# A change to a kernel

A Trainium2 kernel in raw Bass. Each change is traced through the code before it is run; then its result is given, and at the end why.

## The inputs

The reference program's inputs, by name, type and shape:

~~~text
x: float32 [8, 100, 256]
ctx_512: float32 [8, 361, 128]
L0_attn_Wk: float32 [256, 256]
L0_attn_bk: float32 [256]
L0_attn_Wv: float32 [256, 1024]
L0_attn_bv: float32 [1024]
L0_attn_Wf: float32 [1024, 256]
L0_attn_bf: float32 [256]
L0_xattn_Wq: float32 [256, 256]
L0_xattn_bq: float32 [256]
L0_xattn_Wk: float32 [128, 256]
L0_xattn_bk: float32 [256]
L0_xattn_Wv: float32 [128, 256]
L0_xattn_bv: float32 [256]
L0_ffn_W_shared: float32 [256, 256]
L0_ffn_b_shared: float32 [256]
L0_ffn_W_experts: float32 [8, 256, 256]
L0_ffn_b_experts: float32 [8, 256]
L0_ffn_W_router: float32 [8, 256]
L0_ffn_b_router: float32 [8]
L1_attn_w_qkv: float32 [768, 256]
L1_attn_w_proj: float32 [256, 256]
L1_attn_b_proj: float32 [256]
L1_xattn_Wq: float32 [256, 256]
L1_xattn_bq: float32 [256]
L1_xattn_Wk: float32 [128, 256]
L1_xattn_bk: float32 [256]
L1_xattn_Wv: float32 [128, 256]
L1_xattn_bv: float32 [256]
L1_xattn_Wo: float32 [256, 256]
L1_xattn_bo: float32 [256]
L1_ffn_centroids: float32 [8, 256]
L1_ffn_routing_bias: float32 [8]
L1_ffn_Wfc_r: float32 [8, 1024, 256]
L1_ffn_Wproj_r: float32 [8, 256, 1024]
L1_ffn_Wfc_sh: float32 [2, 1024, 256]
L1_ffn_Wproj_sh: float32 [2, 256, 1024]
L2_attn_w_qkv: float32 [256, 768]
L2_attn_b_qkv: float32 [768]
L2_attn_w_proj: float32 [256, 256]
L2_attn_b_proj: float32 [256]
L2_xattn_Wq: float32 [256, 1024]
L2_xattn_Wk: float32 [128, 1024]
L2_xattn_Wv: float32 [128, 1024]
L2_xattn_Wo: float32 [1024, 256]
L2_xattn_bo: float32 [256]
L2_ffn_w1_w: float32 [1024, 256]
L2_ffn_w1_s: float32 [1024]
L2_ffn_w2_w: float32 [1024, 256]
L2_ffn_w2_s: float32 [1024]
L2_ffn_h1_w: float32 [1024, 1024]
L2_ffn_h1_s: float32 [1024]
L2_ffn_h2_w: float32 [1024, 1024]
L2_ffn_h2_s: float32 [1024]
L2_ffn_w3_w: float32 [256, 1024]
L2_ffn_w3_s: float32 [256]
L3_attn_Wq: float32 [256, 256]
L3_attn_Wk: float32 [256, 64]
L3_attn_Wv: float32 [256, 64]
L3_attn_Wo: float32 [256, 256]
L3_xattn_Wq: float32 [256, 256]
L3_xattn_Wkv: float32 [512, 128]
L3_xattn_Wo: float32 [256, 256]
L3_ffn_gru_w_ih: float32 [3072, 256]
L3_ffn_gru_w_hh: float32 [3072, 1024]
L3_ffn_expr_w: float32 [1024, 256]
L3_ffn_ctx_w: float32 [1024, 256]
L3_ffn_ctx_b: float32 [1024]
L3_ffn_gate_w: float32 [8, 512, 256]
L3_ffn_up_w: float32 [8, 512, 256]
L3_ffn_down_w: float32 [8, 256, 512]
L3_ffn_shared_gate_w: float32 [512, 256]
L3_ffn_shared_up_w: float32 [512, 256]
L3_ffn_shared_down_w: float32 [256, 512]
~~~

## The kernel

This version passes the check below. Parts that the changes do not touch are left out, as marked.

~~~python
from contextlib import ExitStack, contextmanager
import numpy as np
import concourse.bass as bass
from concourse import mybir
F32 = mybir.dt.float32
I32 = mybir.dt.int32
ACT = mybir.ActivationFunctionType
ALU = mybir.AluOpType
AX = mybir.AxisListType.X
B, S, D, E = 8, 100, 256, 8
T = B * S
P = 128
C = D // P
# ... lines 14 to 18 left out
F1, E1 = 1024, 10
F2 = 1024
F3, E3 = 512, 9
G, ED = 1024, 128
HALF = T // 2
# ... lines 24 to 34 left out
WA, WA_N = packing(
# ... lines 36 to 51 left out
AT_WORK = 21500
AT_PAIRS = 15300
AT_FW2 = 27900
AT_PJ3 = 31996
AT_FW = 34300
# ... lines 57 to 63 left out
MASKED_TILES = dict(causal=2, wide=0, first=2, whole=0, mixture=0, turned=0, cross=0, band=2)
SCALED = dict(causal=0, wide=8, first=0, whole=0, mixture=0, turned=1, cross=0, band=0)
PEAKS = dict(causal=0, wide=8, first=0, whole=1, mixture=0, turned=1, cross=0, band=0)
WA_USED = WA["r_a_bv"][0]
# ... lines 68 to 75 stand in the diff
        self.before, self.now = dict(d_evac=2, a_evac=2), {}
        self.lap, self.per, self.parity = None, {}, {"d": 0, "a": 0}
    def add(self, key, n=1):
        self.now[key] = self.now.get(key, 0) + n
        return self.now[key]
    def got(self, key):
        return self.now.get(key, 0)
    def value(self, key, n):
        value = self.before.get(key, 0) + n
        assert value > 0, (key, value)
        if self.lap is not None and self.per.get(key, 0):
            return self.lap * self.per[key] + value
        return value
    def wait(self, key, n):
        self.eng.wait_ge(self.sems[key], self.value(key, n))
    def next(self, key, n=1):
        self.wait(key, self.add(key, n))
    @contextmanager
    def laps(self, laps, per):
        for key, n in self.now.items():
            self.before[key] = self.before.get(key, 0) + n
        self.now, self.per = {}, per
        with self.eng.Fori(0, laps) as lap:
            self.lap = lap
            yield lap
        wrong = {key: n for key, n in self.now.items() if per.get(key) != n}
        assert not wrong, (wrong, self.now)
        for key, n in per.items():
            self.before[key] = self.before.get(key, 0) + laps * n
        self.now, self.lap, self.per = {}, None, {}
def build(nc, dram, out):
    with ExitStack() as ctx:
        def sb(name, shape):
            return ctx.enter_context(nc.sbuf_tensor(name, shape, F32))
        def scratch(name, shape):
            return nc.dram_tensor(name, shape, F32, kind="Internal").ap()
        X = sb("X", [S, B * D])
        XN = sb("XN", [S, B * D])
        XNT = sb("XNT", [P, C, T])
        const = sb("const_sb", [P, CONST_N])
# ... lines 116 to 123 stand in the diff
        cent = sb("cent", [P, C * E])
        kone = sb("kone", [P, 1])
        causalT = sb("causalT", [S, S])
        peak = sb("peak", [S, 8])
# ... lines 128 to 133 left out
        pair_rows = scratch("pair_rows", (PAIR_TILES * P, D))
        pair_outs = scratch("pair_outs", (PAIR_TILES * P, D))
# ... lines 136 to 145 left out
        h0T = arena[:, AT_WORK:AT_WORK + 6400].rearrange("p (f t) -> p f t", f=8)
# ... lines 147 to 152 left out
        w3 = arena[:, 4096:6144].rearrange("p (f d) -> p f d", f=8)
        w3s = arena[:, 6144:6400]
# ... lines 155 to 162 stand in the diff
            a = arena[:, at_:at_ + n_]
            return a if len(dims) == 1 else a.rearrange("p (%s) -> p %s" % (" ".join(names_), " ".join(names_)), **dict(zip(names_[:-1], dims)))
# ... lines 165 to 170 stand in the diff
        pair_h = block_of(AT_PAIRS + 1280, 2, 8, P)
        pair_y = block_of(AT_PAIRS + 3328, 2, D)
# ... lines 173 to 182 left out
        rows_i = arena[0:S, at_sort + 444:at_sort + 460].bitcast(I32)
# ... lines 184 to 186 left out
        pair_back = arena[0:S, AT_W12:AT_W12 + 16 * D].rearrange("p (b k d) -> p b k d", b=B, k=2)
# ... lines 188 to 219 left out
        h3 = arena[:, 8192:8192 + 3200].rearrange("p (f t) -> p f t", f=4)
        silu3 = arena[:, 12288:12288 + 800].rearrange("p (r t) -> p r t", r=2)
# ... lines 222 to 296 left out
        names = (
            "d_full", "d_evac", "a_full", "a_evac",
            "xn", "root_in", "root_out", "gate_d", "gate_e", "turn0", "turn1", "v_step", "a_step", "silu", "phase", "raw",
            "gates0", "gates1", "pre", "rz_done", "n_in", "n_done", "h_new", "h_turned", "xw0", "xw1", "l_x0", "l_x1", "l_whh",
            "pen_in", "R_used", "zeroed",
# ... lines 302 to 308 stand in the diff
            "o_turn", "l_out")
        sem = {name: ctx.enter_context(nc.semaphore(name)) for name in names}
        block = ctx.enter_context(nc.Block())
# ... lines 312 to 317 stand in the diff
            n = own
            for p, kinds in KINDS.items():
                if p == ph:
                    return n + sum(table[kinds[m // B]] for m in range(i))
# ... lines 322 to 351 left out
        def _(pe):
            n = Count(pe, sem)
            def open_unit(ring):
                n.wait(ring + "_evac", n.got(ring + "_evac") - 1)
                bank = RING[ring] + n.parity[ring]
                n.parity[ring] ^= 1
                return banks[:, bank, :], n.add(ring + "_evac")
            def evacuated(ring, unit=None):
                n.wait(ring + "_evac", n.got(ring + "_evac") if unit is None else unit)
            def full(ring, last):
                last.then_inc(sem[ring + "_full"], 1)
                n.add(ring + "_full")
# ... lines 364 to 378 left out
            def wait(name, value):
                if passed.get(name, 0) < value:
                    pe.wait_ge(sem[name], value)
                    passed[name] = value
            opened, ring, held = [0, 0], [1], []
# ... lines 384 to 392 left out
            def need(*key):
                _, _, evac, value = unit_of(key)
# ... lines 395 to 688 left out
            def wide_step(ph, i, r, e):
# ... lines 690 to 722 left out
                if 0 <= p - 1 < 8 * B:
# ... lines 724 to 730 left out
                    for c, (lo, hi) in enumerate(EXACT):
                        for jj in range(2):
                            head = 2 * u + jj
                            last = nc.tensor.matmul(wide_out[0][64 * jj:64 * jj + 64, columns_of(u % 4)],
                                                    vW[0:hi - lo, j % 2, c, 64 * head:64 * head + 64],
                                                    pTw[0:hi - lo, (p - 1) % 2, jj, columns_of(c)], start=c == 0, stop=c == KC - 1,
                                                    skip_group_check=True)
# ... lines 738 to 741 left out
            def stream(ph):
# ... lines 743 to 794 left out
                wait("t_free", before(TILES_OF, ph, items_of(ph)))
                wait("sc_free", before(ROUNDS, ph, items_of(ph)))
                for e in range(2):
                    wait("m_evac%d" % e, opened[e])
# ... lines 799 to 810 left out
            def all_features(ring, parts, half):
                u, k = open_unit(ring)
                for i, (w, x) in enumerate(parts):
                    last = nc.tensor.matmul(u[:, 0:HALF], w, x[:, half * HALF:(half + 1) * HALF],
                                            start=i == 0, stop=i == len(parts) - 1)
                full(ring, last)
                return k
            def down(hid, w, chunks):
                for b in range(B):
                    tokens("d", [(hid[:, f, b * S:(b + 1) * S], w[:, f, :]) for f in range(chunks)], D)
# ... lines 821 to 830 left out
            def features(w, units):
# ... lines 832 to 839 stand in the diff
                    later = u[0:S, (b + 1) * E:B * E].rearrange("p (b e) -> p b e", e=E)
                    nc.tensor.matmul(later, ones[0:S, 0:S], chosen[:, b, :].unsqueeze(1).to_broadcast([S, B - 1 - b, E]),
                                     start=False, stop=b == B - 2, skip_group_check=True)
                for b in range(B):
# ... lines 844 to 859 stand in the diff
                        f = 4 * half + q
                        for kk in range(C):
# ... lines 862 to 902 stand in the diff
            pe.wait_ge(sem["l_w2"], 48)
            for f in range(8):
                for half in range(2):
                    all_features("a", [(w1[:, kk, f * P:(f + 1) * P], XNT[:, kk, :]) for kk in range(C)], half)
# ... lines 907 to 925 left out
            def input_gates(i):
                rows = min(P, T - i * P)
                for q in range(6):
                    ring = "ad"[q % 2]
# ... lines 930 to 951 left out
            def gates(i, c, blocks, opens=False):
# ... lines 953 to 959 left out
            with pe.Fori(0, S // 2) as t:
                for i in range(2):
# ... lines 962 to 965 left out
                    gates(i, 0, (4, 5, 6, 7)).then_inc(sem["gates0"], 1)
                    gates(i, 1, (2, 3))
                    gates(i, 1, (4, 5, 6, 7)).then_inc(sem["gates1"], 1)
            pe.wait_ge(sem["l_ew"], 16)
            pe.wait_ge(sem["h_turned"], 2 * S + 2)
            for b in range(B):
                for j in range(2):
                    tokens("a", [(XNT[:, kk, b * S:(b + 1) * S], ew[:, kk, 512 * j:512 * j + 512]) for kk in range(C)], 512)
# ... lines 974 to 989 stand in the diff
            def take():
                n.next("a_full")
                bank = RING["a"] + n.parity["a"]
                n.parity["a"] ^= 1
                n.add("a_evac")
                return banks[:, bank, :]
            def evac(dst, rows, cols, func=ACT.Copy, scale=1.0):
                nc.scalar.activation(dst, like(dst, take()[0:rows, 0:cols]), func, scale=scale).then_inc(sem["a_evac"], 1)
            def taken(*key):
                u, full_, evac_, value = unit_of(key)
                act.wait_ge(sem[full_], value)
# ... lines 1001 to 1174 left out
            def features(units):
                for i in units:
                    evac(h0T[:, i // 2, i % 2 * HALF:i % 2 * HALF + HALF], P, HALF, ACT.Gelu)
            features(range(16))
            n.wait("gate_d", n.add("gate_d"))
            nc.scalar.activation(small[:, 12, :, 0], small[:, 11, :, 0], ACT.Exp).then_inc(sem["gate_e"], 1)
# ... lines 1181 to 1191 left out
            gated = n.got("d_evac")
            for f in range(8):
                for half in range(2):
                    if 2 * f + half >= 2:
                        n.wait("d_evac", gated + 2 * f + half - 1)
                    u = take()
                    nc.scalar.activation(silu2[:, half, :], u[:, 0:HALF], ACT.Silu, scale=s2[:, 0, f:f + 1]
                                         ).then_inc(sem["a_evac"], 1)
            for i in range(16):
                dst = h1T if i < 8 else h0T
                for half in range(2):
                    u = take()
                    nc.scalar.activation(dst[:, i % 8, half * HALF:(half + 1) * HALF], u[:, 0:HALF], ACT.Gelu,
                                         scale=s2[:, 2 + i // 8, i % 8:i % 8 + 1]).then_inc(sem["a_evac"], 1)
# ... lines 1206 to 1226 left out
            for b in range(B):
                if b:
                    act.wait_ge(sem["R_used"], b)
                for j in range(2):
                    evac(ex[:, 512 * j:512 * j + 512], S, 512)
# ... lines 1232 to 1246 stand in the diff
            steps = [0]
            def step(ins):
                steps[0] += 1
                ins.then_inc(sem["v_step"], 1)
                dve.wait_ge(sem["v_step"], steps[0])
# ... lines 1252 to 1258 left out
            def laps(count, per):
                dve.sem_clear(sem["v_step"])
                steps[0] = 0
                with n.laps(count, per) as lap:
                    yield lap
                    settle()
                    dve.sem_clear(sem["v_step"])
                    steps[0] = 0
            def take():
                n.next("d_full")
                bank = RING["d"] + n.parity["d"]
                n.parity["d"] ^= 1
                n.add("d_evac")
                return banks[:, bank, :]
            def emptied(last):
                last.then_inc(sem["d_evac"], 1)
            def own():
                n.wait("d_evac", n.got("d_evac"))
            def kernel_rows(u, chunks, width=S):
                return u[:, 0:chunks * width].rearrange("p (k s) -> p k s", k=chunks)
            def evac(dst, rows, cols):
                emptied(nc.vector.tensor_copy(dst, like(dst, take()[0:rows, 0:cols])))
# ... lines 1281 to 1292 left out
            def pick_two(nb, value, score):
# ... lines 1294 to 1308 left out
            def shares(nb):
                t = lambda i: small[:, i, 0:nb, :]
                col = lambda i: small[:, i, 0:nb, 0:1]
                nc.vector.tensor_tensor(col(11), col(10), col(7), ALU.subtract).then_inc(sem["gate_d"], 1)
                n.add("gate_d")
                n.next("gate_e")
                step(nc.vector.tensor_scalar(col(2), col(12), 1.0, None, ALU.add))
                step(nc.vector.reciprocal(col(5), col(2)))
                step(nc.vector.tensor_tensor(col(7), col(12), col(5), ALU.mult))
            def top_two(nb, value, score, gate, ready):
                t = lambda i: small[:, i, 0:nb, :]
                col = lambda i: small[:, i, 0:nb, 0:1]
                wide_ = lambda a: a.to_broadcast([S, nb, E])
                pick_two(nb, value, score)
                shares(nb)
                step(nc.vector.tensor_tensor(t(3), t(8), wide_(col(5)), ALU.mult))
                step(nc.vector.tensor_tensor(t(4), t(9), wide_(col(7)), ALU.mult))
                ready(nc.vector.tensor_tensor(gate, t(3), t(4), ALU.add))
            def taken(*key):
                u, full_, evac_, value = unit_of(key)
                dve.wait_ge(sem[full_], value)
                return u, evac_
            def emptied_now(last, *key):
                _, _, evac_, value = unit_of(key)
# ... lines 1333 to 1414 left out
            def divided(ph, i):
                kind, oT = kind_of(ph, i), mem[ph]["oT"]
                if kind == "whole":
                    u, _ = taken(ph, "pv", i)
                    xs = X[:, (i % B) * D:(i % B + 1) * D]
# ... lines 1420 to 1426 left out
            def add_out(ph, i):
                u, _ = taken(ph, "out", i)
                xs = X[:, (i % B) * D:(i % B + 1) * D]
# ... lines 1430 to 1442 left out
            def expert_pair(ph, i, j):
                b = i % B
                xs = X[:, b * D:(b + 1) * D]
# ... lines 1446 to 1463 left out
            def wide_step(ph, i, r, e):
# ... lines 1465 to 1485 left out
                if 0 <= p + 8 < 8 * B and v_ < 6:
                    c, half = v_ // 2, v_ % 2
                    u_, evac_ = taken(ph, "vW", j, v_)
# ... lines 1489 to 1541 left out
            nc.vector.memset(stats[:, :, :], 0.0).then_inc(sem["d_evac"], 2)
            nc.vector.memset(small[:, :, :, :], 0.0).then_inc(sem["a_evac"], 2)
# ... lines 1544 to 1553 left out
            def norm_all():
# ... lines 1555 to 1564 left out
                last.then_inc(sem["xn"], 1)
                n.next("xn")
# ... lines 1567 to 1578 stand in the diff
                nc.vector.tensor_tensor(below, rank.unsqueeze(1).to_broadcast([S, E, E]), rank.unsqueeze(2).to_broadcast([S, E, E]), ALU.is_gt)
                nc.vector.tensor_scalar(steps_of, rank, float(P), -float(P), ALU.mult, ALU.add)
                for k in range(3):
                    last = nc.vector.tensor_scalar(tile_no[:, k * E:k * E + E], rank[0:1], -1.0, float(E * (k + 1)), ALU.mult, ALU.add)
                step(last)
            def pairs_chosen():
                nc.vector.tensor_tensor(chosen, small[:, 8], small[:, 9], ALU.add).then_inc(sem["picked"], 1)
            def pairs_placed():
# ... lines 1587 to 1601 left out
                nc.vector.tensor_copy(rows_i, rows_f.rearrange("p k b -> p (k b)")).then_inc(sem["placed"], 1)
# ... lines 1603 to 1607 left out
                nc.vector.tensor_copy(tiles_i, tiles_f).then_inc(sem["tiles_known"], 1)
            def shared_rows(then=None):
                for b in range(B):
                    xs = X[:, b * D:(b + 1) * D]
                    emptied(nc.vector.tensor_tensor(xs, xs, take()[0:S, 0:D], ALU.add))
                    if then is not None:
# ... lines 1614 to 1637 stand in the diff
                            last = nc.vector.scalar_tensor_tensor(xs, pair_back[:, b, k, :], small[:, 5 + 2 * k, b, 0:1], xs, ALU.mult, ALU.add)
                        step(last)
            phase_over()
# ... lines 1641 to 1648 left out
            n.wait("d_evac", n.got("d_evac"))
            signal("raw")
            dve.wait_ge(sem["raw"], 2)
            pick_two(B, small[:, 0], small[:, 1])
            pairs_chosen()
# ... lines 1654 to 1661 stand in the diff
            dve.wait_ge(sem["l_wb"], 16 * 4)
            stream("B")
            phase_over()
# ... lines 1665 to 1673 left out
            for b in range(B):
                xs = X[:, b * D:(b + 1) * D]
# ... lines 1676 to 1684 left out
            n.wait("a_evac", n.got("a_evac"))
# ... lines 1686 to 1707 left out
            with dve.Fori(0, S // 2) as t:
                for i in range(2):
                    for c in range(2):
# ... lines 1711 to 1713 left out
                        dve.wait_ge(sem["gates%d" % c], 2 * t + i + 1)
# ... lines 1715 to 1731 left out
                dve.sem_clear(sem["v_step"])
# ... lines 1733 to 1738 stand in the diff
                step(nc.vector.tensor_tensor(prod, rb, rb, ALU.mult))
# ... lines 1740 to 1745 left out
                n.wait("a_evac", n.add("a_evac", 2))
# ... lines 1747 to 1781 left out
            emptied(nc.vector.tensor_scalar(pen[:, 9:10], take()[0:S, 0:1], 1.0 / T, 1.0, ALU.mult, ALU.add))
# ... lines 1783 to 1801 stand in the diff
            def step(ins):
                steps[0] += 1
                ins.then_inc(sem["g_step"], 1)
                pool.wait_ge(sem["g_step"], steps[0])
# ... lines 1806 to 1818 left out
            def presets(ph):
                step(nc.gpsimd.memset(mem[ph]["vX"], 0.0))
                step(nc.gpsimd.memset(mem[ph]["tops"], 0.0))
                for u in range(2):
# ... lines 1823 to 1828 stand in the diff
            presets("A")
# ... lines 1830 to 1832 left out
            for g in range(2):
                norm_group("A", 0, g)
                pool.wait_ge(sem["ln"], g + 1)
                for b in range(4 * g, 4 * g + 4):
                    xs = X[:, b * D:(b + 1) * D]
# ... lines 1838 to 1846 left out
            pool.wait_ge(sem["phase"], 1)
# ... lines 1848 to 1858 stand in the diff
            pool.wait_ge(sem["l_wb"], 16 * 4)
# ... lines 1860 to 1872 stand in the diff
            for g in range(2):
                norm_group("C", 0, g)
            pool.wait_ge(sem["set_open"], 1)
            presets("C")
            step(nc.gpsimd.memset(vS.rearrange("p b (j e) -> p (b j) e", j=4)[:, :, HD:], 1.0))
# ... lines 1878 to 1883 stand in the diff
                sp.dma_start(dst, dram[name]).then_inc(sem[s], n)
            load(const[:, :], "const", "l_const")
            sp.dma_start(X[:, :].rearrange("s (b d) -> s b d", b=B), dram["x"].rearrange("b s d -> s b d")).then_inc(sem["l_x"], 16)
            n = Count(sp, sem)
            first_end = WA["x_wq"][0]
            sp.dma_start(arena[:, 0:first_end], dram["WA"][:, 0:first_end]).then_inc(sem["l_wa0"], 16)
            def row_of(name):
                at_, n_ = WA[name]
                return dram["WA"][0:1, at_:at_ + n_]
            f_at, f_n = WA["f_b"]
            for b in range(4):
                sp.dma_start(f_b4[32 * b:32 * b + 9, :], dram["WA"][0:9, f_at:f_at + f_n]).then_inc(sem["l_small"], 16)
# ... lines 1896 to 1904 left out
            sp.dma_start(arena[:, first_end:WA_USED], dram["WA"][:, first_end:WA_USED]).then_inc(sem["l_wa"], 16)
# ... lines 1906 to 1908 left out
            sp.dma_start(cent[:, :], dram["centroids"]).then_inc(sem["l_rb"], 16)
            sp.dma_start(rbias[:, :], dram["routing_bias"].partition_broadcast(S)).then_inc(sem["l_rb"], 16)
            turned_rows = turned.rearrange("b (c p s) -> b p c s", c=C, p=P)
            turned_back = turned.rearrange("b (s d) -> b s d", s=S)
            for b in range(B):
                _, _, evac_, value = unit_of(("A", "pv", 3 * B + b))
                sp.wait_ge(sem[evac_], value)
                sp.dma_start(turned_rows[b], XNT[:, :, columns_of(b)]).then_inc(sem["o_turn"], 16)
                sp.wait_ge(sem["o_turn"], 16 * b + 16)
                if b >= 2:
                    _, full_, _, value = unit_of(("A", "oR", 3 * B + b - 2))
                    sp.wait_ge(sem[full_], value)
                sp.dma_start(XN[:, b * D:(b + 1) * D], turned_back[b]).then_inc(sem["turn%d" % (b % 2)], 16)
            fcs = dram["fc"].rearrange("(e p) n -> e p n", e=E1)
            pjs = dram["pj"].rearrange("(e p) n -> e p n", e=E1)
            words = lambda at_, n_: arena[:, at_:at_ + n_]
            sp.wait_ge(sem["phase"], 1)
            sp.dma_start(words(up_at[1], 2048), fcs[E]).then_inc(sem["l_shared"], 16)
            sp.wait_ge(sem["l_shared"], 16)
            sp.dma_start(words(down_at[1], 2048), pjs[E]).then_inc(sem["l_shared"], 16)
            sp.wait_ge(sem["zero_set"], 1)
            sp.dma_start(pair_rows.rearrange("(t p) d -> p t d", p=P), pair_y[:, 0].unsqueeze(1).to_broadcast([P, PAIR_TILES, D])
                         ).then_inc(sem["l_zero"], 16)
            sp.dma_start(arena[:, 0:WB_USED], dram["WB"][:, 0:WB_USED]).then_inc(sem["l_wb"], 16)
# ... lines 1933 to 1936 left out
            sp.dma_start(mem["B"]["ctx"], ctx_rows).then_inc(sem["l_ctxs"], 16)
            sp.wait_ge(sem["l_wb"], 48)
# ... lines 1939 to 1982 stand in the diff
            sp.wait_ge(sem["phase"], 3)
            load(arena[:, 6400:6432], "s2", "l_w2")
            load(arena[:, 4096:6144], "w3", "l_w3")
            sp.dma_start(w3s[0:S, :], dram["w3s"].partition_broadcast(S)).then_inc(sem["l_w3"], 16)
            def load_last_pair():
                load(arena[:, AT_WC:AT_WC + WC_N], "WC", "l_wc")
                sp.dma_start(mem["C"]["ctx"], ctx_rows).then_inc(sem["l_ctxs"], 16)
# ... lines 1990 to 2001 left out
            for i in range(16):
                if i >= 4:
                    sp.wait_ge(sem["a_evac"], MARK["slots"][i - 4])
# ... lines 2005 to 2007 left out
            sp.wait_ge(sem["phase"], 4)
# ... lines 2009 to 2018 left out
            for i in range(TILES):
                rows = min(P, T - i * P)
                sp.wait_ge(sem["a_evac"], MARK["xw"]["a_evac"] + 3 * i + 3)
                sp.wait_ge(sem["d_evac"], MARK["xw"]["d_evac"] + 3 * i + 3 + (i > 0))
# ... lines 2023 to 2047 left out
            sp.wait_ge(sem["l_h1"], 64 * (S // 2 + 1))
            for b in range(B):
# ... lines 2050 to 2066 stand in the diff
def pad_heads(w):
    w = w.reshape(-1, H, HD)
# ... lines 2069 to 2098 left out
def layouts(a):
# ... lines 2100 to 2142 left out
    return dict(
        const=pack(CONST, CONST_N, constants()), x=a["x"], ctxT=context.reshape(B * CTX, NKP),
        WA=pack(WA, WA_N, wa), WB=pack(WB, WB_N, wb), WC=pack(WC, WC_N, wc),
# ... lines 2146 to 2153 left out
        dn=stack(list(t("down_w")) + [t("shared_down_w")]))
def kernel(**inputs):
# ... lines 2156 to 2159 left out
    dram = {name: nc.dram_tensor(name, m.shape, F32, kind="ExternalInput").ap() for name, m in arrays.items()}
# ... lines 2161 to 2163 left out
~~~

## The check

Each version is built for the chip and then run in the instruction-level simulator with its race detector on. The run must end, and the outputs must be finite and agree with the reference within bounds. A version can fail by a data race, a semaphore race, a deadlock, NaN or inf, wrong values, a read of memory that it has not written, or a refusal by the build. The simulator fills memory that was never written with NaN and refuses most reads of bytes that still belong to an earlier tile.

## Change 1, to the kernel above

~~~diff
--- before.py
+++ after.py
@@ -68,8 +68,6 @@
 WB_USED = WB["r_bv"][0]
 SMALL_LOADS = 10
 PAIR_TILES = (T * 2 + E * (P - 1)) // P
-LAP_F3 = dict(d_evac=16, a_evac=8)
-LAP_F3.update(d_full=LAP_F3["d_evac"], a_full=LAP_F3["a_evac"])
 class Count:
     def __init__(self, eng, sems):
         self.eng, self.sems = eng, sems
@@ -116,8 +114,6 @@
         arena = sb("arena", [P, ARENA])
         stats = sb("stats", [S, B, 8])
         rstd = sb("rstd", [S, 2 * B])
-        gates = sb("gates", [S, E1, B])
-        gate_now = sb("gate_now", [S, B])
         idle = sb("idle", [S, 96])
         idle_g = sb("idle_g", [S, 1])
         small = sb("small", [S, 16, B, E])
@@ -155,8 +151,6 @@
         s2 = arena[:, 6400:6432].rearrange("p (m f) -> p m f", m=4)
         y2 = arena[:, 6656:6656 + 2 * D].rearrange("p (i d) -> p i d", i=2)
         silu2 = arena[:, AT_WORK2:AT_WORK2 + 800].rearrange("p (r t) -> p r t", r=2)
-        gu3 = arena[:, AT_FW:AT_FW + 2048].rearrange("p (u k f) -> p u k f", u=2, k=2)
-        dn3 = arena[:, AT_FW + 2048:AT_FW + 3072].rearrange("p (f d) -> p f d", f=4)
         def block_of(at_, *dims):
             n_ = int(np.prod(dims))
             names_ = "abc"[:len(dims)]
@@ -165,6 +159,10 @@
         up_at = (AT_W12, AT_FW, AT_FW2)
         down_at = (AT_W12 + 2048, AT_FW + 2048, AT_PJ3)
         up_w = [block_of(a_, 2, 1024) for a_ in up_at]
+        gate_up_w = [block_of(a_, 2, 2, 512) for a_ in up_at]
+        held_down = block_of(AT_PJ3 + 1024, 4, D)
+        shared_slot = PAIR_TILES % 3
+        small_down_w = [block_of(a_, 4, D) for a_ in down_at]
         down_w = [block_of(a_, 8, D) for a_ in down_at]
         pair_x = block_of(AT_PAIRS, 3, D)
         pair_xT = block_of(AT_PAIRS + 768, 2, C, P)
@@ -302,7 +300,7 @@
             "m_full0", "m_full1", "m_evac0", "m_evac1", "sc_full", "sc_free", "t_full", "t_masked", "t_free", "t_free_d", "ln", "known", "rotated", "set_open", "set_done", "y_set", "psum_set", "g_step", "peaks", "scaled", "divided", "gelu", "gates_ready", "doubled",
             "l_ctxs", "l_wo", "l_wa0", "l_small",
             "picked", "placed", "tiles_known", "zero_set", "xt_full", "xt_evac", "y_ready",
-            "l_zero", "l_sorted", "l_up0", "l_up1", "l_up2", "l_down0", "l_down1", "l_down2", "l_shared",
+            "l_zero", "l_sorted", "l_held", "l_up0", "l_up1", "l_up2", "l_down0", "l_down1", "l_down2", "l_shared",
             "l_px0", "l_px1", "l_px2", "l_py0", "l_py1", "l_back0", "l_back1", "l_back2", "l_back3",
             "l_const", "l_x", "l_wa", "l_wb", "l_wc", "l_rb", "l_w2", "l_s0", "l_s1",
             "l_s2", "l_s3", "l_w3", "l_gru", "l_cw", "l_h0", "l_h1", "l_gu", "l_dn", "l_ew", "l_R0", "l_R1",
@@ -312,6 +310,10 @@
         RING = {"d": 4, "a": 6}
         MARK = {}
         UNIT = {}
+        def load_of(stage, t):
+            return 16 * (stage * sum(k % 3 == t % 3 for k in range(PAIR_TILES + 1)) + t // 3 + 1)
+        def rows_of(stage, t, ring):
+            return 16 * (stage * sum(k % ring == t % ring for k in range(PAIR_TILES)) + t // ring + 1)
         def kind_of(ph, i):
             return KINDS[ph][i // B] if 0 <= i < B * len(KINDS[ph]) else None
         def before(table, ph, i, own=0):
@@ -832,8 +834,8 @@
                 for i in units:
                     k = all_features("a", [(w[:, kk, i // 2 * P:i // 2 * P + P], XNT[:, kk, :]) for kk in range(C)], i % 2)
                 return n.value("a_full", k)
-            def sort_pairs(k):
-                pe.wait_ge(sem["picked"], k)
+            def sort_pairs(stage):
+                pe.wait_ge(sem["picked"], stage + 1)
                 u, _ = open_unit("d")
                 nc.tensor.matmul(u[0:S, 0:B * E], earlier, chosen.rearrange("p b e -> p (b e)"), start=True, stop=False, skip_group_check=True)
                 for b in range(B - 1):
@@ -844,16 +846,18 @@
                     last = nc.tensor.matmul(u[0:S, B * E:B * E + E], ones[0:S, 0:S], chosen[:, b, :], start=b == 0, stop=b == B - 1,
                                             skip_group_check=True)
                 full("d", last)
-            def turn_pairs(t):
-                pe.wait_ge(sem["l_px%d" % (t % 3)], 16 * (t // 3 + 1))
+            def turn_pairs(stage, t):
+                pe.wait_ge(sem["l_px%d" % (t % 3)], rows_of(stage, t, 3))
                 if t >= 2:
-                    pe.wait_ge(sem["xt_evac"], t - 1)
+                    pe.wait_ge(sem["xt_evac"], stage * PAIR_TILES + t - 1)
                 for kk in range(C):
                     last = nc.tensor.transpose(banks[:, t % 2, kk * P:kk * P + P], pair_x[:, t % 3, kk * P:kk * P + P], ident)
                 last.then_inc(sem["xt_full"], 1)
+            def pairs_ready(stage, t):
+                pe.wait_ge(sem["xt_evac"], stage * PAIR_TILES + t + 1)
+                pe.wait_ge(sem["l_up%d" % (t % 3)], load_of(stage, t) + (16 if stage and t % 3 == shared_slot else 0))
             def pairs_up(t):
-                pe.wait_ge(sem["xt_evac"], t + 1)
-                pe.wait_ge(sem["l_up%d" % (t % 3)], 16 * (t // 3 + 1))
+                pairs_ready(0, t)
                 for half in range(2):
                     u, k = open_unit("a")
                     for q in range(4):
@@ -862,41 +866,42 @@
                             last = nc.tensor.matmul(u[:, q * P:q * P + P], up_w[t % 3][:, kk, f * P:f * P + P], pair_xT[:, t % 2, kk, :],
                                                     start=kk == 0, stop=kk == C - 1, skip_group_check=True)
                     full("a", last)
-                MARK["up"].append(n.value("a_full", k))
+                MARK["up0"].append(n.value("a_full", k))
                 return k
             def pairs_down(t, k):
                 evacuated("a", k)
-                pe.wait_ge(sem["l_down%d" % (t % 3)], 16 * (t // 3 + 1))
+                pe.wait_ge(sem["l_down%d" % (t % 3)], load_of(0, t))
                 u, k = open_unit("d")
                 for f in range(8):
                     last = nc.tensor.matmul(u[:, 0:D], pair_h[:, t % 2, f, :], down_w[t % 3][:, f, :], start=f == 0, stop=f == 7)
                 full("d", last)
-                MARK["down"].append(n.value("d_full", k))
-            MARK["up"], MARK["down"] = [], []
+                MARK["down0"].append(n.value("d_full", k))
+            for name in ("up0", "down0", "up1", "down1"):
+                MARK[name] = []
             pe.wait_ge(sem["l_shared"], 16)
             features(up_w[1], range(8))
-            sort_pairs(1)
+            sort_pairs(0)
             MARK["shared1_up"] = features(up_w[1], range(8, 16))
             evacuated("a")
             pe.wait_ge(sem["l_shared"], 32)
             down(h0T, down_w[1], 8)
             MARK["shared1_down"] = n.value("d_full", n.got("d_evac"))
-            turn_pairs(0)
+            turn_pairs(0, 0)
             ups = []
             RING["a"] = 2
             for t in range(PAIR_TILES + 1):
                 if t + 1 < PAIR_TILES:
-                    turn_pairs(t + 1)
+                    turn_pairs(0, t + 1)
                 if t < PAIR_TILES:
                     ups.append(pairs_up(t))
                 if t >= 1:
                     pairs_down(t - 1, ups[t - 1])
             RING["a"] = 6
-            pe.wait_ge(sem["l_up%d" % (PAIR_TILES % 3)], 16 * (PAIR_TILES // 3 + 1))
-            features(up_w[PAIR_TILES % 3], range(16))
+            pe.wait_ge(sem["l_up%d" % shared_slot], load_of(0, PAIR_TILES))
+            features(up_w[shared_slot], range(16))
             evacuated("a")
-            pe.wait_ge(sem["l_down%d" % (PAIR_TILES % 3)], 16 * (PAIR_TILES // 3 + 1))
-            down(h0T, down_w[PAIR_TILES % 3], 8)
+            pe.wait_ge(sem["l_down%d" % shared_slot], load_of(0, PAIR_TILES))
+            down(h0T, down_w[shared_slot], 8)
             pe.wait_ge(sem["l_wb"], 16 * 4)
             stream("B")
             turn_all()
@@ -974,16 +979,46 @@
             pe.wait_ge(sem["pen_in"], 1)
             u, k = open_unit("d")
             full("d", nc.tensor.matmul(u[0:S, 0:1], ones[0:S, 0:S], pen[:, 8:9], start=True, stop=True))
-            MARK["F3"] = {key: n.value(key, n.got(key)) for key in ("d_evac", "a_evac")}
-            with n.laps(E3, LAP_F3) as e:
-                pe.wait_ge(sem["l_gu"], 16 * e + 16)
+            def gated_up(t):
+                pairs_ready(1, t)
+                for u_, ring in enumerate("ad"):
+                    u, k = open_unit(ring)
+                    for f in range(4):
+                        for kk in range(C):
+                            last = nc.tensor.matmul(u[:, f * P:f * P + P], gate_up_w[t % 3][:, u_, kk, f * P:f * P + P], pair_xT[:, t % 2, kk, :],
+                                                    start=kk == 0, stop=kk == C - 1, skip_group_check=True)
+                    full(ring, last)
+                MARK["up1"].append(n.value("d_full", k))
+                return k
+            def gated_down(t, k):
+                evacuated("d", k)
+                pe.wait_ge(sem["l_down%d" % (t % 3)], load_of(1, t))
+                u, k = open_unit("d")
                 for f in range(4):
-                    for half in range(2):
-                        all_features("a", [(gu3[:, 0, kk, f * P:(f + 1) * P], XNT[:, kk, :]) for kk in range(C)], half)
-                        all_features("d", [(gu3[:, 1, kk, f * P:(f + 1) * P], XNT[:, kk, :]) for kk in range(C)], half)
-                evacuated("d")
-                pe.wait_ge(sem["l_dn"], 16 * e + 16)
-                down(h3, dn3, 4)
+                    last = nc.tensor.matmul(u[:, 0:D], pair_h[:, t % 2, f, :], small_down_w[t % 3][:, f, :], start=f == 0, stop=f == 3)
+                full("d", last)
+                MARK["down1"].append(n.value("d_full", k))
+            def gated_features(f):
+                for half in range(2):
+                    for u_, ring in enumerate("ad"):
+                        all_features(ring, [(gate_up_w[shared_slot][:, u_, kk, f * P:(f + 1) * P], XNT[:, kk, :]) for kk in range(C)], half)
+            pe.wait_ge(sem["l_up%d" % shared_slot], load_of(1, shared_slot))
+            gated_features(0)
+            sort_pairs(1)
+            for f in range(1, 4):
+                gated_features(f)
+            MARK["shared3_up"] = n.value("d_full", n.got("d_full"))
+            turn_pairs(1, 0)
+            ups = []
+            for t in range(PAIR_TILES + 1):
+                if t + 1 < PAIR_TILES:
+                    turn_pairs(1, t + 1)
+                if t < PAIR_TILES:
+                    ups.append(gated_up(t))
+                if t >= 1:
+                    gated_down(t - 1, ups[t - 1])
+            pe.wait_ge(sem["l_held"], 16)
+            down(h3, held_down, 4)
         @block.scalar
         def _(act):
             n = Count(act, sem)
@@ -1232,15 +1267,22 @@
             for i, norms in enumerate((dots[:, 0:2], small[:, 7])):
                 act.wait_ge(sem["root_in"], i + 1)
                 nc.scalar.activation(norms, norms, ACT.Sqrt).then_inc(sem["root_out"], 1)
+            n.add("d_evac")
+            gated = n.got("d_evac")
+            def gated_features(i):
+                u = take()
+                if i >= 2:
+                    n.wait("d_evac", gated + i - 1 + (1 if i >= 4 else 0))
+                nc.scalar.activation(silu3[:, i % 2, :], u[:, 0:HALF], ACT.Silu).then_inc(sem["a_evac"], 1)
+            for i in range(2):
+                gated_features(i)
             n.wait("gate_d", n.add("gate_d"))
             nc.scalar.activation(small[:, 12, :, 0], small[:, 11, :, 0], ACT.Exp).then_inc(sem["gate_e"], 1)
             n.add("gate_e")
-            n.add("d_evac")
-            with n.laps(E3, LAP_F3):
-                for i in range(8):
-                    n.wait("d_evac", i - 1)
-                    u = take()
-                    nc.scalar.activation(silu3[:, i % 2, :], u[:, 0:HALF], ACT.Silu).then_inc(sem["a_evac"], 1)
+            for i in range(2, 8):
+                gated_features(i)
+            for t in range(PAIR_TILES):
+                evac(pair_h[:, t % 2, 4:8, :].rearrange("p f t -> p (f t)"), P, 512, ACT.Silu)
         @block.vector
         def _(dve):
             n = Count(dve, sem)
@@ -1567,12 +1609,6 @@
                 n.add("a_evac", B)
             def phase_over():
                 signal("phase")
-            def experts(lap_gate):
-                step(nc.vector.tensor_copy(gate_now[:, :].unsqueeze(1), gates[:, bass.ds(lap_gate, 1), :]))
-            def weighted():
-                for b in range(B):
-                    xs = X[:, b * D:(b + 1) * D]
-                    emptied(nc.vector.scalar_tensor_tensor(xs, take()[0:S, 0:D], gate_now[:, b:b + 1], xs, ALU.mult, ALU.add))
             def sort_tables():
                 rank = cst("rank")[0:S, :]
                 nc.vector.tensor_scalar(earlier, cst("causal")[0:S, :], -1.0, None, ALU.is_lt)
@@ -1614,24 +1650,28 @@
                         own()
                         then(b)
                 own()
-            def pair_tiles():
+            def pair_tiles(stage):
                 def turned(t):
-                    dve.wait_ge(sem["xt_full"], t + 1)
+                    dve.wait_ge(sem["xt_full"], stage * PAIR_TILES + t + 1)
                     nc.vector.tensor_copy(pair_xT[:, t % 2].rearrange("p k t -> p (k t)"), banks[:, t % 2, 0:D]).then_inc(sem["xt_evac"], 1)
                 turned(0)
                 for t in range(PAIR_TILES + 1):
                     if t + 1 < PAIR_TILES:
                         turned(t + 1)
+                    if stage == 1 and t < PAIR_TILES:
+                        n.next("a_evac")
+                        emptied(nc.vector.tensor_tensor(pair_h[:, t % 2, 0:4, :].rearrange("p f t -> p (f t)"), take()[:, 0:512],
+                                                        pair_h[:, t % 2, 4:8, :].rearrange("p f t -> p (f t)"), ALU.mult))
                     if t >= 1:
                         k = t - 1
                         u = take()
                         if k >= 2:
-                            dve.wait_ge(sem["l_py%d" % (k % 2)], 16 * (k // 2))
+                            dve.wait_ge(sem["l_py%d" % (k % 2)], rows_of(stage, k - 2, 2))
                         emptied(nc.vector.tensor_copy(pair_y[:, k % 2], u[:, 0:D]))
                         signal("y_ready")
-            def pairs_back():
+            def pairs_back(stage):
                 for g in range(4):
-                    dve.wait_ge(sem["l_back%d" % g], 64)
+                    dve.wait_ge(sem["l_back%d" % g], 64 * stage + 64)
                     for k in range(2):
                         for b in range(2 * g, 2 * g + 2):
                             xs = X[:, b * D:(b + 1) * D]
@@ -1654,8 +1694,8 @@
             pairs_placed()
             shares(B)
             shared_rows()
-            pair_tiles()
-            pairs_back()
+            pair_tiles(0)
+            pairs_back(0)
             shared_rows(statistics)
             n.add("a_evac", 32 + 2 * PAIR_TILES)
             phase_over()
@@ -1733,6 +1773,7 @@
                 steps[0] = 0
             eight = lambda a: a.rearrange("p (e d) -> p e d", d=ED)
             dve.wait_ge(sem["h_turned"], 2 * S + 2)
+            sort_tables()
             for b in range(B):
                 dve.wait_ge(sem["l_R%d" % (b % 2)], 16 * (b // 2 + 1))
                 rb = R[:, b % 2, :]
@@ -1783,19 +1824,20 @@
             own()
             step(nc.vector.tensor_scalar(t(0), t(6), pen[:, 9:10], None, ALU.mult))
             step(nc.vector.tensor_copy(t(1), t(0)))
-            top_two(B, small[:, 0], small[:, 1], gates[:, 0:E, :].rearrange("p e b -> p b e"), step)
-            step(nc.vector.memset(gates[:, E:E1, :], 1.0))
-            phase_over()
-            with laps(E3, LAP_F3) as e:
-                experts(e)
-                for f in range(4):
-                    for half in range(2):
-                        n.next("a_evac")
-                        emptied(nc.vector.tensor_tensor(h3[:, f, half * HALF:(half + 1) * HALF], take()[:, 0:HALF],
-                                                        silu3[:, half, :], ALU.mult))
-                weighted()
-                own()
-            phase_over()
+            pick_two(B, small[:, 0], small[:, 1])
+            pairs_chosen()
+            def gated_features(i):
+                n.next("a_evac")
+                emptied(nc.vector.tensor_tensor(h3[:, i // 2, i % 2 * HALF:i % 2 * HALF + HALF], take()[:, 0:HALF], silu3[:, i % 2, :], ALU.mult))
+            for i in range(2):
+                gated_features(i)
+            pairs_placed()
+            shares(B)
+            for i in range(2, 8):
+                gated_features(i)
+            pair_tiles(1)
+            pairs_back(1)
+            shared_rows(lambda b: phase_over() if b % 4 == 3 else None)
         @block.gpsimd
         def _(pool):
             steps = [0]
@@ -1823,6 +1865,20 @@
                     head_ones = mem[ph]["vX"][:, u].rearrange("p c (h e) -> p c h e", h=H)
                     nc.gpsimd.memset(head_ones[0:120, 0:2, :, HD:], 1.0)
                     step(nc.gpsimd.memset(head_ones[0:KR, 2:3, :, HD:], 1.0))
+            def scatter(stage):
+                pool.wait_ge(sem["placed"], stage + 1)
+                for b in range(B):
+                    for k in range(2):
+                        nc.gpsimd.indirect_dma_start(pair_rows[:, :], bass.IndirectOffsetOnAxis(ap=rows_i[:, k * B + b:k * B + b + 1], axis=0),
+                                                     XN[:, b * D:(b + 1) * D], None).then_inc(sem["l_sorted"], 16)
+            def gather(stage):
+                for i in range(2):
+                    pool.wait_ge(sem["l_py%d" % i], rows_of(stage, PAIR_TILES - 2 + i, 2))
+                for b in range(B):
+                    for k in range(2):
+                        nc.gpsimd.indirect_dma_start(pair_back[:, b, k, :], None, pair_outs[:, :],
+                                                     bass.IndirectOffsetOnAxis(ap=rows_i[:, k * B + b:k * B + b + 1], axis=0)
+                                                     ).then_inc(sem["l_back%d" % (b // 2)], 16)
             pool.wait_ge(sem["l_const"], 16)
             for lo, hi in ((ident[:, 16:17], ident[:, 48:49]), (kone[:, :], ident[:, 80:81]), (kone[:, :], ident[:, 112:113])):
                 step(nc.gpsimd.tensor_tensor(kone[:, :], lo, hi, ALU.add))
@@ -1848,11 +1904,7 @@
             step(nc.gpsimd.memset(pair_y[:, 0], 0.0))
             nc.gpsimd.memset(idle_g[:, :], 0.0).then_inc(sem["zero_set"], 1)
             pool.wait_ge(sem["l_zero"], 16)
-            pool.wait_ge(sem["placed"], 1)
-            for b in range(B):
-                for k in range(2):
-                    nc.gpsimd.indirect_dma_start(pair_rows[:, :], bass.IndirectOffsetOnAxis(ap=rows_i[:, k * B + b:k * B + b + 1], axis=0),
-                                                 XN[:, b * D:(b + 1) * D], None).then_inc(sem["l_sorted"], 16)
+            scatter(0)
             head_ones = mem["B"]["vC"].rearrange("p u (h e) -> p (u h) e", e=32)[:, :, HD:]
             step(nc.gpsimd.memset(head_ones, 1.0))
             step(nc.gpsimd.memset(mem["B"]["tops"], 0.0))
@@ -1860,13 +1912,7 @@
             step(nc.gpsimd.tensor_scalar(cbq, wb("bq"), 0.25, None, ALU.mult))
             step(nc.gpsimd.tensor_scalar(cbk, wb("bk"), kone[:, :], None, ALU.add))
             nc.gpsimd.memset(idle_g[:, :], 0.0).then_inc(sem["set_done"], 1)
-            for i in range(2):
-                pool.wait_ge(sem["l_py%d" % i], 16 * ((PAIR_TILES + 1 - i) // 2))
-            for b in range(B):
-                for k in range(2):
-                    nc.gpsimd.indirect_dma_start(pair_back[:, b, k, :], None, pair_outs[:, :],
-                                                 bass.IndirectOffsetOnAxis(ap=rows_i[:, k * B + b:k * B + b + 1], axis=0)
-                                                 ).then_inc(sem["l_back%d" % (b // 2)], 16)
+            gather(0)
             for s in range(2):
                 for g in range(2):
                     norm_group("B", s, g)
@@ -1878,6 +1924,8 @@
             nc.gpsimd.memset(idle_g[:, :], 0.0).then_inc(sem["set_done"], 1)
             for g in range(2):
                 norm_group("C", 1, g)
+            scatter(1)
+            gather(1)
         @block.sync
         def _(sp):
             def load(dst, name, s, n=16):
@@ -1939,44 +1987,51 @@
             sp.dma_start(arena[16:17, WB["wo"][0]:WB["wo"][0] + D], bias_of("r_bo")).then_inc(sem["l_wb"], 16)
             def expert_of(t):
                 return sp.value_load(tiles_i[0:1, t:t + 1], min_val=0, max_val=E - 1)
-            def load_up(t):
-                if t == 1:
+            def load_up(stage, t):
+                if t == 1 and stage == 0:
                     sp.wait_ge(sem["a_full"], MARK["shared1_up"])
+                if t == shared_slot and stage == 1:
+                    sp.wait_ge(sem["d_full"], MARK["shared3_up"])
                 if t >= 3:
-                    sp.wait_ge(sem["a_full"], MARK["up"][t - 3])
-                sp.dma_start(words(up_at[t % 3], 2048), fcs[bass.ds(expert_of(t), 1)].rearrange("o p n -> (o p) n")
-                             if t < PAIR_TILES else fcs[E + 1]).then_inc(sem["l_up%d" % (t % 3)], 16)
-            def load_down(t):
-                if t == 1:
+                    sp.wait_ge(sem["da"[stage == 0] + "_full"], MARK["up%d" % stage][t - 3])
+                experts = (fcs, gus)[stage]
+                sp.dma_start(words(up_at[t % 3], 2048), experts[bass.ds(expert_of(t), 1)].rearrange("o p n -> (o p) n")
+                             if t < PAIR_TILES else experts[E + 1]).then_inc(sem["l_up%d" % (t % 3)], 16)
+            def load_down(stage, t):
+                if t == 1 and stage == 0:
                     sp.wait_ge(sem["d_full"], MARK["shared1_down"])
                 if t >= 3:
-                    sp.wait_ge(sem["d_full"], MARK["down"][t - 3])
-                sp.dma_start(words(down_at[t % 3], 2048), pjs[bass.ds(expert_of(t), 1)].rearrange("o p n -> (o p) n")
-                             if t < PAIR_TILES else pjs[E + 1]).then_inc(sem["l_down%d" % (t % 3)], 16)
-            def load_rows(t):
+                    sp.wait_ge(sem["d_full"], MARK["down%d" % stage][t - 3])
+                experts, n_ = ((pjs, 2048), (dns, 1024))[stage]
+                sp.dma_start(words(down_at[t % 3], n_), experts[bass.ds(expert_of(t), 1)].rearrange("o p n -> (o p) n")
+                             if t < PAIR_TILES else experts[E + 1]).then_inc(sem["l_down%d" % (t % 3)], 16)
+            def load_rows(stage, t):
                 if t >= 3:
-                    sp.wait_ge(sem["xt_full"], t - 2)
+                    sp.wait_ge(sem["xt_full"], stage * PAIR_TILES + t - 2)
                 sp.dma_start(pair_x[:, t % 3], pair_rows[t * P:t * P + P]).then_inc(sem["l_px%d" % (t % 3)], 16)
-            def store_rows(t):
-                sp.wait_ge(sem["y_ready"], t + 1)
+            def store_rows(stage, t):
+                sp.wait_ge(sem["y_ready"], stage * PAIR_TILES + t + 1)
                 sp.dma_start(pair_outs[t * P:t * P + P], pair_y[:, t % 2]).then_inc(sem["l_py%d" % (t % 2)], 16)
-            sp.wait_ge(sem["tiles_known"], 1)
-            load_up(0)
-            load_down(0)
-            load_up(1)
-            load_down(1)
-            sp.wait_ge(sem["l_sorted"], 16 * 16)
-            for t in range(3):
-                load_rows(t)
-            for t in range(PAIR_TILES + 2):
-                if t + 2 <= PAIR_TILES:
-                    load_up(t + 2)
-                if t + 3 < PAIR_TILES:
-                    load_rows(t + 3)
-                if t + 2 <= PAIR_TILES:
-                    load_down(t + 2)
-                if t >= 2:
-                    store_rows(t - 2)
+            def tile_transfers(stage, last):
+                sp.wait_ge(sem["tiles_known"], stage + 1)
+                for t in range(2):
+                    load_up(stage, t)
+                    load_down(stage, t)
+                sp.wait_ge(sem["l_sorted"], 16 * 16 * (stage + 1))
+                for t in range(3):
+                    load_rows(stage, t)
+                for t in range(PAIR_TILES + 2):
+                    if t + 2 <= last:
+                        load_up(stage, t + 2)
+                    if t + 3 < PAIR_TILES:
+                        load_rows(stage, t + 3)
+                    if t + 2 <= last:
+                        load_down(stage, t + 2)
+                    if t >= 2:
+                        store_rows(stage, t - 2)
+            gus = dram["gu"].rearrange("(e p) n -> e p n", e=E3)
+            dns = dram["dn"].rearrange("(e p) n -> e p n", e=E3)
+            tile_transfers(0, PAIR_TILES)
             sp.wait_ge(sem["phase"], 2)
             load(arena[:, AT_W12:AT_W12 + 2048], "w1", "l_w2")
             load(arena[:, AT_W12 + 2048:AT_W12 + 4096], "w2", "l_w2")
@@ -2050,17 +2105,15 @@
                 if b >= 2:
                     sp.wait_ge(sem["R_used"], b - 1)
                 sp.dma_start(R[:, b % 2, :], history[b]).then_inc(sem["l_R%d" % (b % 2)], 16)
-            gus = dram["gu"].rearrange("(e p) n -> e p n", e=E3)
-            dns = dram["dn"].rearrange("(e p) n -> e p n", e=E3)
-            with sp.Fori(0, E3) as e:
-                sp.wait_ge(sem["a_evac"], e * LAP_F3["a_evac"] + MARK["F3"]["a_evac"])
-                sp.wait_ge(sem["d_evac"], e * LAP_F3["d_evac"] + MARK["F3"]["d_evac"] - 8)
-                sp.dma_start(arena[:, AT_FW:AT_FW + 2048], gus[bass.ds(e, 1)].rearrange("o p n -> (o p) n")).then_inc(sem["l_gu"], 16)
-                sp.wait_ge(sem["d_evac"], e * LAP_F3["d_evac"] + MARK["F3"]["d_evac"])
-                sp.dma_start(arena[:, AT_FW + 2048:AT_FW + 3072], dns[bass.ds(e, 1)].rearrange("o p n -> (o p) n")).then_inc(sem["l_dn"], 16)
-            sp.wait_ge(sem["phase"], 6)
-            sp.dma_start(out.rearrange("b s d -> s b d"), X[:, :].rearrange("s (b d) -> s b d", b=B)).then_inc(sem["l_out"], 16)
-            sp.wait_ge(sem["l_out"], 16)
+                if b == 1:
+                    sp.dma_start(words(up_at[shared_slot], 2048), gus[E]).then_inc(sem["l_up%d" % shared_slot], 16)
+                    sp.dma_start(words(AT_PJ3 + 1024, 1024), dns[E]).then_inc(sem["l_held"], 16)
+            tile_transfers(1, PAIR_TILES - 1)
+            for g in range(2):
+                sp.wait_ge(sem["phase"], 6 + g)
+                sp.dma_start(out[4 * g:4 * g + 4].rearrange("b s d -> s b d"), X[:, 4 * g * D:4 * g * D + 4 * D].rearrange("s (b d) -> s b d", b=4)
+                             ).then_inc(sem["l_out"], 16)
+            sp.wait_ge(sem["l_out"], 32)
 def rows_first(w):
     k, m = w.shape
     return np.ascontiguousarray(w.reshape(k // P, P, m).transpose(1, 0, 2).reshape(P, -1))
~~~

### Trace

1. Hunks in order.
   - `LAP_F3` goes. SBUF `gates`, `gate_now` and the views `gu3`, `dn3` go.
   - Views `gate_up_w`, `held_down`, `small_down_w` and constant `shared_slot` are added over the arena. Semaphore `l_held` is added.
   - Helpers `load_of` and `rows_of` appear. PE's `sort_pairs`, `turn_pairs`, `pairs_up` and `pairs_down` get a stage.
   - PE's last expert loop becomes `gated_features`, `gated_up`, `gated_down` plus `down(h3, held_down, 4)`.
   - ACT's last loop becomes eight SiLUs to `silu3` and twenty to `pair_h[.., 4:8, ..]`.
   - DVE's tail is rewritten. Two `phase_over()` calls go, and one lambda calling `phase_over()` comes.
   - Pool gains `scatter(1)` and `gather(1)`.
   - SP gains `tile_transfers`, early shared loads, and an output in two halves waiting on `phase` 6 and 7.

2. Constants: T=800, so `PAIR_TILES` = (1600 + 8·127)//128 = 2616//128 = 20, and `shared_slot` = 2. Among k in 0..20 each residue mod 3 has 7 members, so `load_of(1, t)` = 16·(7 + t//3 + 1).

3. Do the `l_up2` counts agree? Stage 0 loads t = 2, 5, ..., 20, seven in all, to 112. The early `gus[E]` load makes 128, which is `load_of(1, shared_slot)`. Tile 2 makes 144, and `pairs_ready` asks 128 + 16. Tile 17 makes 16·14 = 224, and the wait is 208 + 16. Slots 0 and 1 have seven loads in each stage. `l_down2` has no early load, since that one uses `l_held`, and `load_of(1, 2)` = 128 is its eighth load. Closed by those sums.

4. Row counts: `l_px` slots have 7, 7 and 6 loads per stage, as `rows_of` counts. `l_py` slots have 10 each; `gather(1)` asks `rows_of(1, 18 + i, 2)` = 16·(10 + 9 + 1) = 320, twenty stores. `l_sorted` reaches 512 and is asked 512. `l_back` gets 64 per stage and is asked 128. These agree.

5. Does the held down weight overlap a tile load? `held_down` covers 33020..34044. Slot 2's `small_down_w` covers 31996..33020, since its load is 1024 words, and `AT_FW` begins at 34300. Slot 2's up weights end at 27900 + 2048 = 29948. They are disjoint. Whether earlier users of words 27900 on are done when SP issues the load at b == 1 turns on left-out lines.

6. Is slot 2's shared up weight overwritten early? `load_up(1, 2)` waits `d_full` for `MARK["shared3_up"]`, set after the last gated feature matmul. The Trainium skill's TensorE page says matmuls complete in program order, so the last one's increment covers all earlier readers. Closed.

7. ACT's `gated` arithmetic: d-ring units are i=0, i=1, the sort unit, then i=2..7. Reusing `silu3[i % 2]` needs evacuation of i−2. For i=2 that is gated+1, i=3 gated+2, i=4 gated+4, i=7 gated+7. The code's `gated + i - 1 + (1 if i >= 4 else 0)` gives the same. DVE takes two gated units, then `pairs_placed()`, then six. Its inner lines are left out, but it must consume the sort unit, as in stage 0.

8. Can ACT's write of `pair_h[:, 0, 4:8]` for tile 2 overtake DVE's read for tile 0? PE order is up0, up1, down0, up2. `gated_down(0)` runs `evacuated("d", k)`, which waits for the tile-0 multiply, before up2 issues. ACT's tile-2 read needs up2's `a_full`. DVE's rewrite of blocks 0:4 needs up2's `d_full`, after down0's matmuls. Closed.

9. Ring order in stage 1: PE fills d as up0, up1, down0, up2, down1, and so on to up19, down18, down19. DVE takes mult0, mult1, down0, mult2, down1, ending mult19, down18, down19. Transposes use banks 0 and 1, the rings 4 to 7. `turn_pairs(1, 2)` waits `xt_evac` 21, and `turned(0)` supplies 21. No cycle here.

10. Stores: `pair_y[:, k % 2]` for k=0,1 of stage 1 has no `l_py` wait. `gather(0)` waited for both final stage-0 stores, and `pairs_back(0)` waited for its `l_back` before DVE went on. Closed.

11. The output: DVE ends with `shared_rows(lambda b: phase_over() if b % 4 == 3 else None)`. Its loop runs `own()` then `then(b)` for b=0..7, so the lambda signals at b=3 and b=7, twice. SP waits `sem["phase"], 6 + g`: 6, then 7. Is 7 ever reached?

12. Let h be the `phase` increments in unchanged lines. The old kernel added two after them: one after `memset(gates[:, E:E1, :], 1.0)`, one after the expert laps. Its final count was h+2, and its output DMA waited only `phase` 6 before reading all of X. If h+2 were 7, the 6 would come before the laps, and `weighted()` would write X with nothing ordering the read, a race the passing kernel cannot have. If h+2 were below 6 the old wait would hang. So h = 4. This fits `sp.wait_ge(sem["phase"], 4)` as the last earlier wait printed.

13. In the new kernel both old increments are removed and the lambda supplies two: b=3 brings 5, b=7 brings 6. Neither `pair_tiles(1)` nor `pairs_back(1)` signals `phase`; `y_ready` is another semaphore. The final value is 6.

14. SP with g=0 waits 6, which comes after b=7. It stores images 0 to 3. With g=1 it waits 7, and DVE's program is over, so no printed engine line raises it further. SP never issues the second half and never reaches `l_out` 32. This holds on every schedule.

15. The remaining place: `pair_rows` slots not scattered in stage 1 keep stage-0 rows, which are written and finite, and their outputs are not gathered. No earlier failure shows there.

16. Weighing: the counts for tiles, rings and slots agree. The overlap question of step 5 is open but has no printed evidence against it. The certain fault is the `phase` count, 6 reached against 7 asked. The forecast is that SP stays in its last phase wait and the run does not end.

Verdict before the run: it deadlocks (chance of passing: 5 in 100).

### Result

The version deadlocked.

~~~text
DeadlockException: Deadlock detected!
simulate(): machine quiescent with 5 timeline(s) still parked — deadlock:
  The program has branches, so an instruction said to be still to come may never run.
  Core 0: SP is stuck at I-17815 (DMACopy, kernel.py:2114): phase (Sem114) is 6 and must be >= 7. Everything found on this core that adds to it has run; DVE I-15332 (Memset, kernel.py:1299) is the last in program order.
  Core 0: PE is stuck at I-17825 (EventSemaphore, just after kernel.py:375): barrier_Pool_Activation_PE_DVE_SP_release (Sem97) is 0 and must be >= 1. PL I-17832 (EventSemaphore) would add 4, but comes 1 instruction after I-17831, where PL is stuck.
  Core 0: DVE is stuck at I-17827 (EventSemaphore, just after kernel.py:1299): barrier_Pool_Activation_PE_DVE_SP_release (Sem97) is 0 and must be >= 1. PL I-17832 (EventSemaphore) would add 4, but comes 1 instruction after I-17831, where PL is stuck.
  Core 0: PL is stuck at I-17831 (EventSemaphore, just after kernel.py:1879): barrier_Pool_Activation_PE_DVE_SP_gather (Sem96) is 3 and must be >= 4. SP I-17828 (Drain, just after kernel.py:2114) would add 1, but comes 2 instructions after I-17815, where SP is stuck.
  Core 0: ACT is stuck at I-17823 (EventSemaphore, just after kernel.py:1032): barrier_Pool_Activation_PE_DVE_SP_release (Sem97) is 0 and must be >= 1. PL I-17832 (EventSemaphore) would add 4, but comes 1 instruction after I-17831, where PL is stuck.
~~~

## Trying a fix

Steps 13 and 14 found it. SP I-17815 waits for `phase` (Sem114) 7, and DVE I-15332 leaves it at 6. The lambda supplies 5 and 6, so the two output waits must ask those; the other parked engines only await SP at the barrier.

~~~diff
--- before.py
+++ after.py
@@ -2111,5 +2111,5 @@
             tile_transfers(1, PAIR_TILES - 1)
             for g in range(2):
-                sp.wait_ge(sem["phase"], 6 + g)
+                sp.wait_ge(sem["phase"], 5 + g)
                 sp.dma_start(out[4 * g:4 * g + 4].rearrange("b s d -> s b d"), X[:, 4 * g * D:4 * g * D + 4 * D].rearrange("s (b d) -> s b d", b=4)
                              ).then_inc(sem["l_out"], 16)
~~~

Count 5 is signalled at b=3 and 6 at b=7, each after `own()`, so each half of X is final before its DMA reads it, and the second half can overlap nothing still written. `l_out` then reaches 32. The new risk is that output values are compared for the first time, so a wrong row, gate or expert weight, hidden by the deadlock, could show. The counts traced agree, which favours a pass. Chance of passing: 87 in 100.

The patched version passed the check.

The patched version passes, which confirms 5 and 6 as the two waits; it was not run on a chip. The patch cures the fault and gives up nothing: images 0 to 3 can now leave at `phase` 5, while DVE still adds to the later images, as the split output set out to do. No other printed wait needs the same mend.

## Why change 1 failed

A wait above the last value that its semaphore reaches never ends; this comes from the code and the message. Before the change, two `phase_over()` calls in the tail, one before and one after the expert laps, met a single wait for the last count, so the count and the wait agreed. A chip would hang too (not run); the Trainium skill's page on debugging hangs names unsatisfiable semaphore waits as a usual cause.

The trace in hindsight. The forecast before the run was right, and by the right cause. Steps 11 to 14 decided it. The four earlier increments were deduced from the old wait rather than read; the final count in the message confirms the total.

Step 1 is wrong in one detail: `pairs_up` and `pairs_down` get no stage parameter. They keep their signatures and are tied to stage 0, as in `pairs_ready(0, t)` and `load_of(0, t)`. Nothing later rests on it.

Step 5 left the reuse of slot 2's words to left-out lines, and step 7 took `pairs_placed()` to consume the sort unit. The patched version, which differs in one line, settles both for the simulator only; neither is a fault there.

To carry over. When a change moves signals on a counted semaphore or splits a wait on it, recount the increments: each wait should ask the count reached at the signal that it needs, here 5 and 6, and none may ask more than the last value reached, here 4 + 2 = 6.
